# A change to a kernel

A Trainium2 kernel in raw Bass. Each change is traced through the code before it is run; then its result is given, and at the end why.

## The inputs

From the reference program:

~~~python
kernel_name = 'mk_lm_tower_d1_tok_ids256_r4_e03eda'
~~~

The reference program's inputs, by name, type and shape:

~~~text
x: int32 [4, 512]
mask_BSS_b0_1: bool [4, 512, 512]
fside_BSS_rel_dist: float32 [4, 512, 512]
L0_tok_atom_embed: float32 [100, 64]
L0_tok_neighbor_embed: float32 [100, 64]
L0_tok_w_rd: float32 [64]
L0_tok_w1: float32 [128, 64]
L0_tok_b1: float32 [64]
L0_tok_gamma: float32 [64]
L0_tok_beta: float32 [64]
L0_tok_w2: float32 [64, 64]
L0_tok_b2: float32 [64]
L0_attn_pos_phases: float32 [4096, 32]
L0_attn_window_deltas: float32 [5]
L0_attn_mc_w: float32 [64, 64]
L0_attn_mc_b: float32 [64]
L0_attn_hop_w1: float32 [96, 64]
L0_attn_hop_b1: float32 [64]
L0_attn_hop_w2: float32 [64, 132]
L0_attn_hop_b2: float32 [132]
L0_attn_cpe_w: float32 [64, 32]
L0_attn_cpe_b: float32 [32]
L0_attn_ve_w: float32 [64, 64]
L0_attn_ve_b: float32 [64]
L0_attn_kce_w: float32 [64, 64]
L0_attn_kce_b: float32 [64]
L0_attn_ksk_w1: float32 [128, 64]
L0_attn_ksk_b1: float32 [64]
L0_attn_ksk_w2: float32 [64, 32]
L0_attn_ksk_b2: float32 [32]
L0_attn_sg_w1: float32 [64, 32]
L0_attn_sg_b1: float32 [32]
L0_attn_sg_w2: float32 [32, 1]
L0_attn_sg_b2: float32 [1]
L0_attn_ln_g: float32 [64]
L0_attn_ln_b: float32 [64]
L0_attn_out_w: float32 [64, 64]
L0_attn_out_b: float32 [64]
L0_ffn_Wg: float32 [64, 8]
L0_ffn_bg: float32 [8]
L0_ffn_W1: float32 [8, 64, 128]
L0_ffn_b1: float32 [8, 128]
L0_ffn_W2: float32 [8, 128, 64]
L0_ffn_b2: float32 [8, 64]
~~~

## The kernel

This version passes the check below. Parts that the changes do not touch are left out, as marked.

~~~python
from contextlib import ExitStack
import numpy as np
import concourse.bass as bass
from concourse import mybir
F32 = mybir.dt.float32
F32R = mybir.dt.float32r
BF16 = mybir.dt.bfloat16
U8 = mybir.dt.uint8
I8 = mybir.dt.int8
I32 = mybir.dt.int32
ALU = mybir.AluOpType
ACT = mybir.ActivationFunctionType
AX_X = mybir.AxisListType.X
P = 128
B, L, D = 4, 512, 64
NG, NH_ = 2, 2
NC = L // P
ATOMS = 100
PH, H, W = 32, 4, 5
E, HID = 8, 128
SGH = 32
EPS = 1e-5
BIG = 2.0 ** 100
PI = float(np.float32(np.pi))
TWO_PI = 6.283185
C1 = 6.28125
C2 = float(2 * np.pi - 6.28125)
ROUND = 1.5 * 2.0 ** 23
MASK_ROWS = 32
BIAS_AT, MASK_AT = D, D + MASK_ROWS
HB = 4
VK = 2 * (2 * D + PH)
EARLY = [("atom_T1", D + 1, ATOMS), ("neigh_T", D, ATOMS), ("w1a_b1", D + 1, D), ("w1b", D, D),
         ("w_rd", D, 1), ("part_id", P, 1), ("gamma", P, 1), ("beta", P, 1), ("w2_bd", P, P),
         ("b2_rows", P, D), ("ident", P, P), ("tri", P, P), ("half_ones", P, NH_)]
FOLD = [("pp_tok", P, NC * PH), ("deltas", P, W), ("kce_T_bd", P, P), ("ksk1c_bd", P, P), ("ksk1c_dup", D, P),
        ("kce_b", D, 1), ("ksk_b1", P, 1), ("vk_bd", P, VK), ("vk_b", P, VK), ("ln_g", P, 1), ("out_bd", P, P),
        ("ln_b", D, P), ("out_w", D, D), ("out_b", P, D)]
LATE = [("pp_T", PH, L), ("hop1x_bd", P, P), ("hop1p", PH, P), ("hop_b1", P, 1), ("ksk1x_bd", P, P),
        ("sg1_bd", P, 2 * SGH), ("sg_b1", 2 * SGH, 1), ("sg2_bd", 2 * SGH, 2), ("sg_b2", P, 1),
        ("ksk2_bd", P, 2 * PH), ("ksk_b2", P, PH), ("hop2c_bd", P, 2 * P), ("hop_b2c", P, P),
        ("hop2w_bd", P, 2 * H), ("hop_b2w", P, H)]
FFN = [("wg_bd", P, 2 * E), ("bg", P, E), ("e_w1", P, E * HID), ("e_w2", P, E * D), ("e_b2", P, D),
       ("tie", P, E)]
ORDER = ("T0 T0 T0 T1 T0 T1 T0 T0 T1 T0 T1 P0 P0 T1 P0 T1 Q0 P0 T1 W0 P0 Q0 P1 Q0 Q0 P1 Q0 Q0 Q0 Q0 P1 C0 P1 "
         "P1 C0 Q1 C0 Q1 C0 C0 Q1 C0 C0 Q1 C0 C0 X0 Q1 X0 Q1 X0 C1 Q1 X0 X0 Q1 C1 X0 C1 X0 C1 X0 C1 X0 C1 X0 "
         "C1 X0 C1 X0 C1 X0 X0 X1 X0 X0 X1 X0 X0 X0 X1 X0 X0 X0 X1 X0 X0 X1 X1 X1 X1 X1 X0 X1 X1 X1 X1 X1 X1 "
         "X1 X1 X1 X1 X1 X1 X1 X1 X1 X1").split()
def follow(stages):
    running = {}
    for name in ORDER:
        if name not in running:
            running[name] = stages[name[0]](int(name[1]))
        next(running[name])
def offsets(table):
    at, out = 0, {}
    for name, rows, cols in table:
        out[name] = (rows, at, at + cols)
        at += cols
    return out, at
def tower(nc, ids, dist, mask, early, folded, late, ffn, mrows, out):
    early_at, early_n = offsets(EARLY)
# ... lines 63 to 65 left out
    with ExitStack() as ctx:
        def sb(name, shape, dt=F32):
            return ctx.enter_context(nc.sbuf_tensor(name, shape, dt))
        def sem(name):
            return ctx.enter_context(nc.semaphore(name))
        bank = [ctx.enter_context(nc.psum_tensor(f"bank{i}", [P, 512], F32)) for i in range(8)]
# ... lines 72 to 74 left out
        fold_sb = sb("fold_sb", [P, fold_n])
        def view(tile, table):
            return {k: tile[0:r, a:b] for k, (r, a, b) in table.items()}
        K = view(early_sb, early_at) | view(late_sb, late_at) | view(ffn_sb, ffn_at) | view(fold_sb, fold_at)
        ones = sb("ones", [P, 512])
# ... lines 80 to 89 left out
        NA = NC * PH + W
# ... lines 91 to 151 left out
        state = dist_flat[:, 3072:3072 + 3 * P].rearrange("p (c d) -> p c d", d=P)
        comb = dist_flat[:, 3584:4096].rearrange("p (c f d) -> p c f d", f=NH_, d=D)
        cc_t = dist_flat[:, 4608:5120]
        t_c = dist_flat[:, 5120:7168].rearrange("p (g t q) -> p g t q", g=NG, t=8)
        th = dist_flat[:, 7168:8192].rearrange("p (t q) -> p t q", t=8)
        h3 = sb("h3", [P, NG, NC, NH_, D])
        xhl = sb("xhl", [P, 8, D + P], F32R)
        x2 = hc
        x2_t = sb("x2_t", [P, L])
        xp1 = [sb(f"xp1_{g}", [P, 8 * P], F32R) for g in range(NG)]
        xp2 = [sb(f"xp2_{g}", [P, 8 * P], F32R) for g in range(NG)]
        score = sb("score", [P, 8, E])
        sel = sb("sel", [P, 8, E])
# ... lines 165 to 167 left out
        rest_in = mask_flat[:, 0:1024]
        picked = slice(MASK_AT, MASK_AT + MASK_ROWS)
        hid = sb("hid", [P, HB, 512])
        y_t = proj[:, 3:5]
        early_in, ids_in, fold_in, late_in, ffn_in = [sem(n + "_in") for n in ("early", "ids", "fold", "late", "ffn")]
        dist_in = [sem(f"dist_in{b}") for b in range(B)]
        stored = sem("stored")
        dve_step, pool_step = sem("dve_step"), sem("pool_step")
        names = """pos_set ones_set w1_centred tables_mm tables_set ids_set spread_mm onehot_set neigh_mm neigh_set diag_off
# ... lines 177 to 183 left out
            x2_centred x2_sq x2t_mm x2t_set xhl_set xp1_mm xp1_set score_mm score_read mask_set xp2_mm xp2_set w1_hi w1_lo
            hid_mm hid_set b2_hi b2_lo y_mm y_copied yt_mm y_set""".split()
        S = {n: sem(n) for n in names}
        hid_bank = (0, 1, 3)
        x_bank = (0, 4)
        turn_bank = (6, 4)
        block = ctx.enter_context(nc.Block())
        def v8(t):
            return t.rearrange("p c f d -> p (c f) d")
        def bc(t, n):
            return t.unsqueeze(2).broadcast_to([P, t.shape[1], n])
        def bc_rows(t, n):
            return t.unsqueeze(2).broadcast_to([t.shape[0], t.shape[1], n])
        def rows_bc(t, n):
            return t.unsqueeze(1).broadcast_to([P, n, t.shape[1]])
        def b3(i):
            return bank[i][:, :].rearrange("p (t d) -> p t d", d=D)
        def pair(t, c):
            return t[:, c, :, :].rearrange("p f d -> p (f d)")
        def flat(t):
            return t.rearrange("p a b -> p (a b)")
        def values(g):
            return vk[:, g, :, 2 * D:4 * D].rearrange("p c (f d) -> p c f d", d=D)
        @block.sync
        def _(sp):
            sp.dma_start(ids_sb, ids).then_inc(ids_in, 16)
            sp.dma_start(early_sb[:, :], early).then_inc(early_in, 16)
            def load(b):
                sp.dma_start(mask_in[:, b], mask[b].rearrange("(c p) j -> p c j", p=P)).then_inc(dist_in[b], 16)
                sp.dma_start(dist_sb[:, b], dist[b].rearrange("(c p) j -> p c j", p=P)).then_inc(dist_in[b], 16)
            load(0)
            load(1)
            sp.dma_start(fold_sb[:, :], folded).then_inc(fold_in, 16)
            load(2)
            load(3)
            sp.dma_start(late_sb[:, :], late).then_inc(late_in, 16)
            sp.dma_start(ffn_sb[:, :], ffn).then_inc(ffn_in, 16)
            sp.wait_ge(S["dist_masked"], 2 * B)
            sp.dma_start(rest_in, mrows).then_inc(ffn_in, 16)
            for g in range(NG):
                for k in range(2):
                    sp.wait_ge(S["y_set"], 2 * g + k + 1)
                    for f in range(NH_):
                        sp.dma_start(out[2 * g + f, 2 * k * P:(2 * k + 2) * P].rearrange("(c p) d -> p c d", p=P),
                                     h[:, g, 2 * k:2 * k + 2, f]).then_inc(stored, 16)
            sp.wait_ge(stored, 2 * 16 * B)
        @block.gpsimd
        def _(pool):
            nc.gpsimd.iota(invpos[:, :], [[1, L]], base=1, channel_multiplier=0,
                           allow_small_or_imprecise_dtypes=True).then_inc(S["pos_set"], 1)
            nc.gpsimd.memset(ones[:, :], 1.0).then_inc(S["ones_set"], 1)
            nc.gpsimd.memset(half_pi[:, :], PI / 2).then_inc(S["ones_set"], 1)
            nc.gpsimd.memset(sq[:, :, D:D + 1], EPS).then_inc(S["ones_set"], 1)
            one = xhl[:, :, 2 * D:2 * D + MASK_ROWS].bitcast(F32)
            nc.gpsimd.memset(one[:, :, 0:1], 1.0).then_inc(S["ones_set"], 1)
            nc.gpsimd.memset(one[:, :, 1:], 0.0).then_inc(S["ones_set"], 1)
            flags = xhl[:, :, 2 * D + MASK_ROWS:].bitcast(F32)
            nc.gpsimd.memset(flags[:, :, 2 * E:2 * E + 1], 1.0).then_inc(S["ones_set"], 1)
            nc.gpsimd.memset(flags[:, :, 2 * E + 1:], 0.0).then_inc(S["ones_set"], 1)
            def token(g):
                for f in range(NH_):
                    b = 2 * g + f
                    pool.wait_ge(dist_in[b], 32)
                    for c in range(NC):
                        diag = mask_sb[:, b, c, c * P:(c + 1) * P].bitcast(I8)
                        nc.gpsimd.affine_select(out=diag, in_=diag, compare_op=ALU.not_equal, fill=0.0, base=0,
                                                pattern=[[-1, P]], channel_multiplier=1).then_inc(S["diag_off"], 1)
                    yield
                yield
                yield
                yield
                yield
                if g == 0:
                    pool.wait_ge(S["trig_set"], 2)
                    for n in range(NG):
                        for f in range(NH_):
                            for k, trig in ((0, ang_cos), (1, ang_sin)):
                                dst = feat[:, n, 1, :, k * PH:(k + 1) * PH].rearrange("p (c f) q -> p c f q", f=2)[:, :, f]
# ... lines 262 to 264 left out
            def project(g):
# ... lines 266 to 268 left out
                pool.wait_ge(S["xt_mm"], g + 1)
                nc.gpsimd.tensor_tensor(v8(x[:, g]), v8(h[:, g]), v8(x[:, g]), ALU.add).then_inc(pool_step, 1)
                pool.wait_ge(pool_step, g + 1)
                nc.gpsimd.tensor_tensor(v8(x[:, g]), v8(x[:, g]), rows_bc(row_bias[:, :], 8),
                                        ALU.add).then_inc(S["hx_set"], 1)
                yield
                yield
                pool.wait_ge(S["vk_set"], NC * (g + 1))
                pool.wait_ge(S["gate_set"], g + 1)
                gate2 = gate[:, g].rearrange("p (c f) -> p c f", f=2).unsqueeze(3).broadcast_to([P, NC, NH_, D])
                nc.gpsimd.tensor_tensor(values(g), values(g), gate2, ALU.mult).then_inc(S["values_set"], 1)
                yield
# ... lines 281 to 310 left out
            def chunks(g):
                for _ in range(9):
                    yield
            def weights(g):
                yield
            def experts(g):
                for _ in range(25):
                    yield
            follow({"T": token, "P": project, "Q": queries, "C": chunks, "W": weights, "X": experts})
        @block.scalar
        def _(act):
            def token(g):
# ... lines 323 to 325 left out
                nc.scalar.copy(neigh[:, 2 * g:2 * g + 2].rearrange("p b c d -> p (b c) d"),
                               b3(5 if g == 0 else 7)).then_inc(S["neigh_set"], 1)
                if g == 0:
                    yield
                yield
                act.wait_ge(S["h1_mm"], g + 1)
                if g:
                    act.wait_ge(S["h1t_mm"], g)
                nc.scalar.copy(h1_t[:, :], bank[4][:, :]).then_inc(S["h1_copied"], 1)
                yield
                act.wait_ge(S["h1t_mm"], g + 1)
# ... lines 337 to 346 left out
                act.wait_ge(S["x_centred"], g + 1)
                nc.scalar.activation(sq[:, :, 0:D], v8(hc[:]), ACT.Square, scale=D ** -0.5).then_inc(S["x_sq"], 1)
                yield
                if g == 0:
# ... lines 351 to 356 left out
            def project(g):
                act.wait_ge(late_in, 16)
                act.wait_ge(S["xt_mm"], g + 1)
                if g:
                    act.wait_ge(S["vk_mm"], NC * g)
                    act.wait_ge(S["ksk_mm"], g)
                nc.scalar.copy(x_t[:, :], bank[0][:, :]).then_inc(S["xt_set"], 1)
                yield
                act.wait_ge(S["hop_mm"], g + 1)
# ... lines 366 to 392 left out
            def queries(g):
# ... lines 394 to 398 left out
                for k in range(2):
                    for n, src, bias, scale in ((3, kph[:, g, k], None, TWO_PI / 2), (2, kph_abs[:, k], half_pi, -TWO_PI / 2)):
                        ins = nc.scalar.activation(feat[:, g, k, :, n * PH:(n + 1) * PH], src, ACT.Sin, scale=scale,
                                                   **({"bias": bias[:, :]} if bias is not None else {}))
                    ins.then_inc(S["k_feat"], 1)
                yield
# ... lines 405 to 419 left out
            def chunks(g):
                for k in range(2):
                    act.wait_ge(S["ktr_mm"], 2 * g + k + 1)
                    if g:
                        act.wait_ge(S["out_mm"], NC * g)
                    nc.scalar.copy(k_t[:, 2 * k:2 * k + 2].rearrange("p c f i -> p (c f i)"),
                                   bank[4 + k][:, :]).then_inc(S["ktr_set"], 1)
                yield
                for k in range(2):
                    act.wait_ge(S["qtr_mm"], 2 * g + k + 1)
                    nc.scalar.copy(q_t[:, 2 * k:2 * k + 2].rearrange("p c f i -> p (c f i)"),
                                   bank[6 + k][:, :]).then_inc(S["qtr_set"], 1)
                yield
# ... lines 433 to 440 left out
                nc.scalar.activation(sq_c[:, :], bank[7][:, :], ACT.Square, scale=D ** -0.5).then_inc(S["comb_sq"], 1)
                nc.scalar.copy(cc_t[:, :], bank[7][:, :]).then_inc(S["cct_set"], 1)
                yield
                yield
                yield
            def weights(g):
                act.wait_ge(ffn_in, 32)
                nc.scalar.copy(eb2[picked, 0:D], K["e_b2"][picked, :]).then_inc(S["b2_hi"], 1)
                nc.scalar.copy(w1lo[:, :], rest_in).then_inc(S["w1_hi"], 1)
                nc.scalar.copy(w1hi[:, :], K["e_w1"]).then_inc(S["w1_hi"], 1)
                yield
            def experts(g):
                act.wait_ge(S["x2_centred"], g + 1)
                nc.scalar.activation(sq[:, :, 0:D], v8(x2[:]), ACT.Square, scale=D ** -0.5).then_inc(S["x2_sq"], 1)
                act.wait_ge(S["x2t_mm"], g + 1)
                nc.scalar.copy(x2_t[:, :], bank[x_bank[g]][:, :]).then_inc(S["x2t_set"], 1)
                yield
                yield
                for k in range(2):
                    act.wait_ge(S["xp1_mm"], 2 * g + k + 1)
                    nc.scalar.copy(xp1[g][:, 512 * k:512 * k + 512], bank[x_bank[g] + k][:, :]).then_inc(S["xp1_set"], 1)
                yield
                yield
                for k in range(2):
                    act.wait_ge(S["xp2_mm"], 2 * g + k + 1)
                    nc.scalar.copy(xp2[g][:, 512 * k:512 * k + 512], bank[x_bank[g] + k][:, :]).then_inc(S["xp2_set"], 1)
                yield
                def copy_y(k):
                    act.wait_ge(S["y_mm"], 8 * g + 4 * k + 4)
                    if g:
                        act.wait_ge(S["yt_mm"], k + 1)
                    nc.scalar.copy(y_t[:, k], bank[2][:, :]).then_inc(S["y_copied"], 1)
                for n in range(19):
                    if n == 10:
                        copy_y(0)
                    if n < 16:
                        at = 16 * g + n
                        act.wait_ge(S["hid_mm"], at + 1)
                        if at >= HB:
                            act.wait_ge(S["y_mm"], (at - HB) // 2 + 1)
                        nc.scalar.activation(hid[:, at % HB], bank[hid_bank[at % 3]][:, :], ACT.Gelu).then_inc(S["hid_set"], 1)
                    yield
                copy_y(1)
                yield
            follow({"T": token, "P": project, "Q": queries, "C": chunks, "W": weights, "X": experts})
        @block.tensor
        def _(pe):
            ident = K["ident"]
            def fold():
                pe.wait_ge(fold_in, 16)
                nc.tensor.matmul(bank[3][:, 0:P], K["kce_T_bd"], K["ksk1c_bd"], start=True, stop=True)
                nc.tensor.matmul(bank[3][:, P:P + 1], K["ksk1c_dup"], K["kce_b"], start=True, stop=True)
                nc.tensor.matmul(bank[3][:, P + 64:P + 64 + D], K["ln_b"], K["out_w"], start=True,
                                 stop=True).then_inc(S["fold_mm"], 1)
            def token(g):
                if g == 0:
                    pe.wait_ge(S["ids_set"], 2)
                    for n in range(B):
                        nc.tensor.matmul(bank[n][0:ATOMS, :], pick_bf[:, n * ATOMS:(n + 1) * ATOMS], ids_bf[:, :],
# ... lines 500 to 508 left out
                for t in range(8):
                    at = (8 * g + t) * P
                    mm = nc.tensor.matmul(b3(5 if g == 0 else 7)[:, t], onehot[:, at:at + P], tables[:, D:2 * D],
                                          start=True, stop=True)
                mm.then_inc(S["neigh_mm"], 1)
# ... lines 514 to 517 left out
                def rows(f):
                    return bank[4][f * D:(f + 1) * D, :]
                for f in range(NH_):
                    b = 2 * g + f
                    nc.tensor.matmul(rows(f), tables[:, 0:D], onehot[:, b * L:(b + 1) * L], start=True, stop=False,
# ... lines 523 to 525 left out
                for j in range(NC):
                    for f in range(NH_):
                        b = 2 * g + f
                        if j % 2 == 0:
# ... lines 530 to 539 left out
                for c in range(NC):
                    mm = nc.tensor.transpose(bank[6][:, c * P:(c + 1) * P], h1_t[:, c * P:(c + 1) * P], ident)
                mm.then_inc(S["h1t_mm"], 1)
                yield
                pe.wait_ge(S["h1_norm"], g + 1)
                pe.wait_ge(S["f_set"], g) if g else pe.wait_ge(S["neigh_set"], 2)
                for c in range(NC):
                    mm = nc.tensor.transpose(bank[7][:, c * P:(c + 1) * P], pair(hn, c), ident)
# ... lines 548 to 577 left out
                def joint(c, i):
                    nc.tensor.matmul(bank[i][:, 0:VK], x_t[:, c * P:(c + 1) * P], K["vk_bd"], start=True,
                                     stop=True).then_inc(S["vk_mm"], 1)
# ... lines 581 to 599 left out
                def center(k, i):
                    for c in (0, 1):
                        mm = nc.tensor.matmul(bank[i][:, c * 256:(c + 1) * 256],
                                              hop_g[:, (2 * k + c) * P:(2 * k + c + 1) * P], K["hop2c_bd"],
                                              start=True, stop=True)
                    mm.then_inc(S["center_mm"], 1)
# ... lines 606 to 617 left out
                nc.tensor.matmul(bank[0][:, 0:8], K["tri"], gate[:, g], start=True, stop=True)
# ... lines 619 to 623 left out
            def queries(g):
                for _ in range(8):
                    yield
            def chunks(g):
                pe.wait_ge(S["k_feat"], 2 * g + 2)
                pe.wait_ge(S["kang_set"], 8)
                if g == 0:
                    pe.wait_ge(S["h_set"], NG)
                pe.wait_ge(S["h3_set"], g) if g else pe.wait_ge(S["h1_copied"], NG)
                if g:
                    pe.wait_ge(S["var_read"], g)
# ... lines 635 to 645 left out
                else:
                    pe.wait_ge(S["h1_norm"], NG)
                    pe.wait_ge(S["f_set"], NG)
                for k in range(2):
                    for t in range(4):
# ... lines 651 to 667 left out
                def chunk_state(c):
                    pe.wait_ge(S["state_set"], 3 * g + c) if c else pe.wait_ge(S["qtr_set"], 2 * g + 1)
                    if c == 0:
                        pe.wait_ge(S["values_set"], g + 1)
                    nc.tensor.matmul(bank[6][0:D, 0:P], feat[:, g, 1, 2 * c, 0:D], vk[:, g, c, 0:P], start=True, stop=True)
                    for f in range(NH_):
                        mm = nc.tensor.matmul(bank[6][D:P, f * D:(f + 1) * D], feat[:, g, 1, 2 * c + f, D:P],
                                              values(g)[:, c, f], start=True, stop=True)
                    mm.then_inc(S["state_mm"], 1)
                def out_rows(c, f):
                    return bank[7][f * D:(f + 1) * D, c * P:(c + 1) * P]
# ... lines 679 to 707 left out
                    mm = nc.tensor.matmul(bank[4][:, c * NH_:(c + 1) * NH_], sq_c[:, c * P:(c + 1) * P], K["half_ones"],
                                          start=True, stop=True)
# ... lines 710 to 717 left out
            def weights(g):
                yield
            def experts(g):
                i = x_bank[g]
                pe.wait_ge(S["x2_centred"], g + 1)
                if g == 0:
                    pe.wait_ge(S["gate_read"], NG)
                    pe.wait_ge(S["st_set"], NG)
                for c in range(NC):
                    mm = nc.tensor.transpose(bank[i][:, c * P:(c + 1) * P], pair(x2, c), ident)
                mm.then_inc(S["x2t_mm"], 1)
                yield
                pe.wait_ge(S["x2t_set"], g + 1)
                if g == 0:
                    pe.wait_ge(S["center_set"], 2 * NG)
                for c in range(NC):
                    mm = nc.tensor.matmul(bank[i + 3][:, c * 2 * E:(c + 1) * 2 * E], x2_t[:, c * P:(c + 1) * P], K["wg_bd"],
# ... lines 735 to 739 left out
                for n in range(2):
                    for t in range(4):
                        mm = nc.tensor.transpose(bank[i + n][:, t * P:(t + 1) * P], f32[:, 4 * n + t, 0:2 * D], ident)
                    mm.then_inc(S["xp1_mm"], 1)
                yield
                yield
                pe.wait_ge(S["mask_set"], g + 1)
                for n in range(2):
                    pe.wait_ge(S["xp1_set"], 2 * g + n + 1)
                    for t in range(4):
                        mm = nc.tensor.transpose(bank[i + n][:, t * P:(t + 1) * P], f32[:, 4 * n + t, D:D + P], ident)
                    mm.then_inc(S["xp2_mm"], 1)
                yield
# ... lines 753 to 756 left out
                def hidden(n):
                    k, e = n // E, n % E
                    if n == 0:
                        pe.wait_ge(S["xp2_set"], 2 * g + 1)
                    if n == E or (n == 1 and g == 0):
                        pe.wait_ge(S["xp2_set"], 2 * g + 2)
                    if n >= 3 or g:
                        pe.wait_ge(S["hid_set"], 16 * g + n - 2)
                    o = bank[hid_bank[(16 * g + n) % 3]][:, :]
                    toks = slice(k * 512, (k + 1) * 512)
                    nc.tensor.matmul(o, w1hi[:, e * HID:(e + 1) * HID], xp1[g][:, toks], start=True, stop=False)
                    nc.tensor.matmul(o, w1lo[:, e * HID:(e + 1) * HID], xp2[g][:, toks], start=False,
                                     stop=True).then_inc(S["hid_mm"], 1)
                def back(n):
                    k, e = n // E, n % E
                    at = 16 * g + n
                    if e == 0:
                        if g or k:
                            pe.wait_ge(S["y_copied"], 2 * g + k)
                        pe.wait_ge(S["b2_lo"], 1)
                        nc.tensor.matmul(bank[2][:, :], eb2[picked, :], xp2[g][picked, k * 512:(k + 1) * 512],
                                         start=True, stop=False)
                    pe.wait_ge(S["hid_set"], at + 2)
                    for j in range(2):
                        mm = nc.tensor.matmul(bank[2][j * D:(j + 1) * D, :], K["e_w2"][:, (e + j) * D:(e + j + 1) * D],
                                              hid[:, (at + j) % HB], start=False, stop=(e == E - 2))
                    mm.then_inc(S["y_mm"], 1)
                def turn(k):
                    pe.wait_ge(S["y_copied"], 2 * g + k + 1)
                    if g == 0:
                        pe.wait_ge(S["state_set"], 3 * NG)
                        pe.wait_ge(S["score_read"], NG)
                    for c in range(4):
                        mm = nc.tensor.transpose(bank[turn_bank[g] + k][:, c * P:(c + 1) * P], y_t[:, k, c * P:(c + 1) * P], ident)
                    mm.then_inc(S["yt_mm"], 1)
                for n in range(19):
                    if n < 16:
                        hidden(n)
                    if n >= 3 and n % 2:
                        back(n - 3)
                    if g and n == 12:
                        turn(0)
                    yield
                if g == 0:
                    turn(0)
                turn(1)
                yield
            follow({"T": token, "P": project, "Q": queries, "C": chunks, "W": weights, "X": experts})
        @block.vector
        def _(dve):
            steps = [0]
            def link(ins):
                steps[0] += 1
                ins.then_inc(dve_step, 1)
                dve.wait_ge(dve_step, steps[0])
            def magnitude(dst, src):
                return nc.vector.tensor_scalar(dst.bitcast(I32), src.bitcast(I32), 0x7FFFFFFF, None, ALU.bitwise_and)
            def rsqrt(out_ap, n, source=rs_v):
                v, a, u, y = source[:, 0:n], rs_a[:, 0:n], rs_u[:, 0:n], rs_y[:, 0:n]
                link(nc.vector.tensor_scalar(y.bitcast(I32), v.bitcast(I32), -0.5, float(0x5F3759DF), ALU.mult, ALU.add))
                link(nc.vector.tensor_tensor(a, y, y, ALU.mult))
                link(nc.vector.tensor_tensor(u, a, v, ALU.mult))
                link(nc.vector.tensor_scalar(a, u, 0.375, -1.25, ALU.mult, ALU.add))
                link(nc.vector.tensor_tensor(a, a, u, ALU.mult))
                link(nc.vector.scalar_tensor_tensor(out=y, in0=a, scalar=1.875, in1=y, op0=ALU.add, op1=ALU.mult))
                link(nc.vector.tensor_tensor(a, y, y, ALU.mult))
                link(nc.vector.scalar_tensor_tensor(out=a, in0=a, scalar=-0.5, in1=v, op0=ALU.mult, op1=ALU.mult))
                link(nc.vector.scalar_tensor_tensor(out=out_ap, in0=a, scalar=1.5, in1=y, op0=ALU.add, op1=ALU.mult))
            def variance(squares):
                link(nc.vector.tensor_reduce(rs_v[:, 0:8], squares[:, :, :], AX_X, ALU.add))
            def centre(dst, src, done):
                link(nc.vector.tensor_reduce(st_sum[:, :], src, AX_X, ALU.add))
                nc.vector.scalar_tensor_tensor(out=dst, in0=bc(st_sum[:, :], D), scalar=-1.0 / D, in1=src,
                                               op0=ALU.mult, op1=ALU.add).then_inc(S[done], 1)
            def tok_tables():
                dve.wait_ge(S["pos_set"], 1)
# ... lines 833 to 835 left out
                dve.wait_ge(early_in, 16)
                nc.vector.tensor_copy(pick_bf.rearrange("k (b a) -> k b a", b=B), bc_rows(K["ident"][0:B, 0:B], ATOMS)).then_inc(S["ids_set"], 1)
                nc.vector.tensor_reduce(w_mean[:, 0:1], K["w1a_b1"], AX_X, ALU.add)
                link(nc.vector.tensor_reduce(w_mean[0:D, 1:2], K["w1b"], AX_X, ALU.add))
                link(nc.vector.tensor_scalar(w_mean[:, 0:1], w_mean[:, 0:1], -1.0 / D, None, ALU.mult))
                link(nc.vector.tensor_scalar(w_mean[0:D, 1:2], w_mean[0:D, 1:2], -1.0 / D, None, ALU.mult))
                nc.vector.tensor_scalar(w1ac[:, :], K["w1a_b1"], w_mean[:, 0:1], None, ALU.add).then_inc(S["w1_centred"], 1)
                nc.vector.tensor_scalar(w1bc[:, :], K["w1b"], w_mean[0:D, 1:2], K["w_rd"], ALU.add,
                                        ALU.mult).then_inc(S["w1_centred"], 1)
                for n in range(4):
                    dve.wait_ge(S["spread_mm"], n + 1)
                    nc.vector.tensor_scalar(onehot[:, n * 512:(n + 1) * 512], bank[n][0:ATOMS, :],
                                            K["part_id"][0:ATOMS, :], None, ALU.is_equal).then_inc(S["onehot_set"], 1)
                dve.wait_ge(S["tables_mm"], 1)
                nc.vector.tensor_copy(tables[:, :], bank[6][0:ATOMS, 0:2 * D]).then_inc(S["tables_set"], 1)
            def mask_batch(b):
                dve.wait_ge(dist_in[b], 32)
                dve.wait_ge(S["diag_off"], NC * (b + 1))
                for k in range(2):
                    rows = slice(2 * k, 2 * k + 2)
                    nc.vector.tensor_tensor(dist_sb[:, b, rows], dist_sb[:, b, rows], mask_sb[:, b, rows],
                                            ALU.mult).then_inc(S["dist_masked"], 1)
# ... lines 858 to 874 left out
            def folded_weights():
                for wide in (K["vk_bd"], K["vk_b"]):
                    blocks = wide[:, 0:4 * D].rearrange("p (k d) -> p k d", d=D)
                    link(nc.vector.tensor_reduce(vk_mean[:, :], blocks, AX_X, ALU.add))
                    link(nc.vector.tensor_scalar(vk_mean[:, :], vk_mean[:, :], -1.0 / D, None, ALU.mult))
                    link(nc.vector.tensor_tensor(blocks, blocks, bc(vk_mean[:, :], D), ALU.add))
                nc.vector.tensor_scalar(outw_g[:, :], K["out_bd"], K["ln_g"], None, ALU.mult)
                dve.wait_ge(S["fold_mm"], 1)
                nc.vector.tensor_tensor(row_bias[:, :], bank[3][:, P + 64:P + 64 + D], K["out_b"],
                                        ALU.add).then_inc(S["fused_set"], 1)
                nc.vector.tensor_tensor(ksk_bias[:, :], bank[3][:, P:P + 1], K["ksk_b1"], ALU.add)
                nc.vector.tensor_copy(wk_bd[:, :], bank[3][:, 0:P]).then_inc(S["fold_set"], 1)
            def token(g):
# ... lines 888 to 898 left out
                rsqrt(st_r[:, :], 8)
                nc.vector.tensor_tensor(v8(hn[:]), b3(6), bc(st_r[:, :], D), ALU.mult).then_inc(S["h1_norm"], 1)
                yield
                yield
                dve.wait_ge(S["h2_mm"], g + 1)
                nc.vector.tensor_tensor(v8(h[:, g]), b3(5), rows_bc(K["b2_rows"], 8), ALU.add).then_inc(S["h_set"], 1)
                dve.wait_ge(S["h_set"], g + 1)
                centre(v8(hc[:]), v8(h[:, g]), "x_centred")
# ... lines 907 to 909 left out
                rsqrt(st_r[:, :], 8)
                nc.vector.tensor_tensor(v8(x[:, g]), v8(hc[:]), bc(st_r[:, :], D), ALU.mult).then_inc(S["x_set"], 1)
                yield
            def project(g):
# ... lines 914 to 922 left out
                def joint(c, i):
                    dve.wait_ge(S["vk_mm"], NC * g + c + 1)
                    nc.vector.tensor_tensor(vk[:, g, c], bank[i][:, 0:VK], K["vk_b"], ALU.add).then_inc(S["vk_set"], 1)
# ... lines 926 to 929 left out
                nc.vector.tensor_tensor(zg[:, g, 0:32].rearrange("p (t h) -> p t h", h=H),
                                        bank[1][:, 0:32].rearrange("p (t h) -> p t h", h=H), rows_bc(K["hop_b2w"], 8), ALU.add)
                nc.vector.tensor_scalar(zg[:, g, 32:40], bank[1][:, 32:40], K["sg_b2"], None, ALU.add).then_inc(S["zg_set"], 1)
                joint(2, 3)
                joint(3, 0)
# ... lines 935 to 948 left out
            def queries(g):
# ... lines 950 to 997 left out
                for k in range(2):
# ... lines 999 to 1006 left out
                    link(nc.vector.tensor_scalar(thn[:, tiles], th[:, tiles], 2 * ROUND, 2 * ROUND, ALU.add, ALU.subtract))
                    nc.vector.tensor_tensor(th[:, tiles], th[:, tiles], thn[:, tiles], ALU.subtract).then_inc(S["th_set"], 1)
                    dve.wait_ge(S["th_set"], 2 * g + k + 1)
                    magnitude(thn[:, tiles], th[:, tiles]).then_inc(S["tha_set"], 1)
                    yield
                dve.wait_ge(S["mag_set"], g + 1)
# ... lines 1013 to 1030 left out
            def chunks(g):
                tri2 = K["tri"].unsqueeze(1).broadcast_to([P, 2, P])
                def masked(c):
                    at = g * NC + c
                    for k in range(2):
                        dve.wait_ge(S["s_mm"], 2 * at + k + 1)
                        if at >= 2:
                            dve.wait_ge(S["out_mm"], at - 1)
                        nc.vector.tensor_tensor(s_m[:, c % 2, k], bank[4 + k][:, 0:2 * P].rearrange("p (f l) -> p f l", f=2),
                                                tri2, ALU.mult).then_inc(S["s_masked"], 1)
                def chunk_state(c):
                    dve.wait_ge(S["state_mm"], 3 * g + c + 1)
                    if c == 0:
                        if g:
                            dve.wait_ge(S["out_mm"], NC * g)
                        nc.vector.tensor_copy(state[:, 0], bank[6][:, 0:P]).then_inc(S["state_set"], 1)
                    else:
                        dve.wait_ge(S["state_set"], 3 * g + c)
                        nc.vector.tensor_tensor(state[:, c], bank[6][:, 0:P], state[:, c - 1],
                                                ALU.add).then_inc(S["state_set"], 1)
# ... lines 1051 to 1059 left out
                dve.wait_ge(S["var_mm"], g + 1)
                nc.vector.tensor_scalar(rs_v[:, 0:8], bank[4][:, 0:8], EPS, None, ALU.add).then_inc(S["var_read"], 1)
                dve.wait_ge(S["var_read"], g + 1)
                rsqrt(st_c[:, :], 8)
                yield
                dve.wait_ge(S["attn_mm"], g + 1)
                link(nc.vector.tensor_tensor(v8(comb[:]), b3(5), bc(st_c[:, :], D), ALU.mult))
                dve.wait_ge(S["hx_set"], g + 1)
                nc.vector.tensor_tensor(v8(h3[:, g]), v8(comb[:]), v8(x[:, g]), ALU.add).then_inc(S["h3_set"], 1)
                yield
            def weights(g):
                dve.wait_ge(S["b2_hi"], 1)
                nc.vector.tensor_tensor(eb2[picked, D:2 * D], K["e_b2"][picked, :], eb2[picked, 0:D].bitcast(F32),
                                        ALU.subtract).then_inc(S["b2_lo"], 1)
                dve.wait_ge(S["w1_hi"], 1)
                nc.vector.tensor_tensor(w1lo[0:MASK_AT, :], rest_in[0:MASK_AT, :], w1lo[0:MASK_AT, :].bitcast(F32),
                                        ALU.subtract).then_inc(S["w1_lo"], 1)
                yield
            def experts(g):
                dve.wait_ge(S["h3_set"], g + 1)
                centre(v8(x2[:]), v8(h3[:, g]), "x2_centred")
                yield
                dve.wait_ge(S["x2_sq"], g + 1)
                variance(sq)
                rsqrt(st_r[:, :], 8)
                dve.wait_ge(S["x2t_mm"], g + 1)
                link(nc.vector.tensor_tensor(v8(x2[:]), v8(x2[:]), bc(st_r[:, :], D), ALU.mult))
                if g:
                    dve.wait_ge(S["xp2_mm"], 2 * g)
                link(nc.vector.tensor_copy(xhl[:, :, D:2 * D], v8(x2[:])))
                nc.vector.tensor_tensor(xhl[:, :, 0:D], v8(x2[:]), xhl[:, :, D:2 * D].bitcast(F32),
                                        ALU.subtract).then_inc(S["xhl_set"], 1)
                yield
                yield
                dve.wait_ge(S["score_mm"], g + 1)
                nc.vector.tensor_tensor(score[:], bank[x_bank[g] + 3][:, 0:64].rearrange("p (t e) -> p t e", e=E),
                                        bc(st_r[:, :], E), ALU.mult).then_inc(S["score_read"], 1)
                dve.wait_ge(S["score_read"], g + 1)
                link(nc.vector.tensor_tensor(score[:], score[:], rows_bc(K["bg"], 8), ALU.add))
                chosen = [sel, sel2]
                for k in range(2):
                    link(nc.vector.tensor_reduce(best[:, :], score[:], AX_X, ALU.max))
                    link(nc.vector.tensor_tensor(chosen[k][:], score[:], bc(best[:, :], E), ALU.is_equal))
                    link(nc.vector.tensor_tensor(chosen[k][:], chosen[k][:], rows_bc(K["tie"], 8), ALU.mult))
                    link(nc.vector.tensor_reduce(best[:, :], chosen[k][:], AX_X, ALU.max))
                    link(nc.vector.tensor_tensor(chosen[k][:], rows_bc(K["tie"], 8), bc(best[:, :], E), ALU.is_equal))
                    if k == 0:
                        link(nc.vector.scalar_tensor_tensor(out=score[:], in0=sel[:], scalar=-3.0e38, in1=score[:],
                                                            op0=ALU.mult, op1=ALU.add))
                flags = xhl[:, :, 2 * D + MASK_ROWS:]
                link(nc.vector.tensor_tensor(flags[:, :, E:2 * E], sel[:], sel2[:], ALU.add))
                nc.vector.tensor_scalar(flags[:, :, 0:E], flags[:, :, E:2 * E].bitcast(F32), -1.0,
                                        1.0, ALU.mult, ALU.add).then_inc(S["mask_set"], 1)
                yield
                yield
                def output(k):
                    dve.wait_ge(S["yt_mm"], 2 * g + k + 1)
                    yt = bank[turn_bank[g] + k][:, :].rearrange("p (c j d) -> p j c d", j=2, d=D)
                    tiles = slice(4 * k, 4 * k + 4)
                    link(nc.vector.tensor_tensor(v8(h[:, g])[:, tiles], yt[:, 1], v8(h3[:, g])[:, tiles], ALU.add))
                    nc.vector.tensor_tensor(v8(h[:, g])[:, tiles], yt[:, 0], v8(h[:, g])[:, tiles],
                                            ALU.add).then_inc(S["y_set"], 1)
                for n in range(-1, 18):
                    if g and n == 12:
                        output(0)
                    yield
                if g == 0:
                    output(0)
                output(1)
                yield
            follow({"T": token, "P": project, "Q": queries, "C": chunks, "W": weights, "X": experts})
def kernel(x, mask_BSS_b0_1, fside_BSS_rel_dist, L0_tok_atom_embed, L0_tok_neighbor_embed, L0_tok_w_rd, L0_tok_w1,
           L0_tok_b1, L0_tok_gamma, L0_tok_beta, L0_tok_w2, L0_tok_b2, L0_attn_pos_phases, L0_attn_window_deltas,
           L0_attn_mc_w, L0_attn_mc_b, L0_attn_hop_w1, L0_attn_hop_b1, L0_attn_hop_w2, L0_attn_hop_b2, L0_attn_cpe_w,
           L0_attn_cpe_b, L0_attn_ve_w, L0_attn_ve_b, L0_attn_kce_w, L0_attn_kce_b, L0_attn_ksk_w1, L0_attn_ksk_b1,
           L0_attn_ksk_w2, L0_attn_ksk_b2, L0_attn_sg_w1, L0_attn_sg_b1, L0_attn_sg_w2, L0_attn_sg_b2, L0_attn_ln_g,
           L0_attn_ln_b, L0_attn_out_w, L0_attn_out_b, L0_ffn_Wg, L0_ffn_bg, L0_ffn_W1, L0_ffn_b1, L0_ffn_W2, L0_ffn_b2):
    import concourse.bacc as bacc
    from concourse.bass_utils import run_bass_kernel_spmd
    f = np.float32
    arr = lambda t: np.asarray(t)
    row = lambda t: np.tile(arr(t)[None, :], (P, 1))
    col = lambda t, n=1: np.tile(arr(t).reshape(-1), n)[:, None]
    def bd(w):
        w = arr(w)
        o = np.zeros((2 * w.shape[0], 2 * w.shape[1]), f)
        o[:w.shape[0], :w.shape[1]] = w
        o[w.shape[0]:, w.shape[1]:] = w
        return o
    def pack(table, parts):
        at, n = offsets(table)
        o = np.zeros((P, n), f)
        for name, (rows, a, b) in at.items():
            o[:rows, a:b] = parts[name]
        return o
    w1, ksk1, hop1 = arr(L0_tok_w1), arr(L0_attn_ksk_w1), arr(L0_attn_hop_w1)
    hop2 = arr(L0_attn_hop_w2).reshape(D, H, PH + 1)
    hopb2 = arr(L0_attn_hop_b2).reshape(H, PH + 1)
    pp = arr(L0_attn_pos_phases)[:L]
    twice = lambda w: np.concatenate([arr(w), arr(w)], axis=1)
    early = pack(EARLY, {
        "atom_T1": np.concatenate([arr(L0_tok_atom_embed).T, np.ones((1, ATOMS), f)]),
        "neigh_T": arr(L0_tok_neighbor_embed).T,
        "w1a_b1": np.concatenate([w1[:D], arr(L0_tok_b1)[None, :]]), "w1b": w1[D:], "w_rd": col(L0_tok_w_rd),
        "part_id": np.arange(P, dtype=f)[:, None], "gamma": col(L0_tok_gamma, 2), "beta": col(L0_tok_beta, 2),
        "w2_bd": bd(L0_tok_w2), "b2_rows": row(L0_tok_b2), "ident": np.eye(P, dtype=f),
        "tri": np.triu(np.ones((P, P), f)),
        "half_ones": (np.arange(P)[:, None] // D == np.arange(NH_)[None, :]).astype(f)})
    parts = {
        "pp_T": pp.T, "pp_tok": pp.reshape(NC, P, PH).transpose(1, 0, 2).reshape(P, NC * PH),
        "deltas": row(L0_attn_window_deltas), "hop1x_bd": bd(hop1[:D]), "hop1p": twice(hop1[D:]),
        "hop_b1": col(L0_attn_hop_b1, 2), "ksk1x_bd": bd(ksk1[:D]), "kce_T_bd": bd(arr(L0_attn_kce_w).T),
        "ksk1c_bd": bd(ksk1[D:]), "ksk1c_dup": twice(ksk1[D:]), "kce_b": col(L0_attn_kce_b),
        "ksk_b1": col(L0_attn_ksk_b1, 2),
        "vk_bd": np.concatenate([bd(L0_attn_mc_w), bd(L0_attn_ve_w), bd(L0_attn_cpe_w)], axis=1),
        "vk_b": row(np.concatenate([arr(t) for t in (L0_attn_mc_b, L0_attn_mc_b, L0_attn_ve_b, L0_attn_ve_b,
                                                     L0_attn_cpe_b, L0_attn_cpe_b)])),
        "sg1_bd": bd(L0_attn_sg_w1), "sg_b1": col(L0_attn_sg_b1, 2), "sg2_bd": bd(L0_attn_sg_w2),
        "sg_b2": col(L0_attn_sg_b2, P), "ksk2_bd": bd(L0_attn_ksk_w2), "ksk_b2": row(L0_attn_ksk_b2),
        "hop2c_bd": bd(hop2[:, :, :PH].reshape(D, P)), "hop_b2c": row(hopb2[:, :PH].reshape(P)),
        "hop2w_bd": bd(hop2[:, :, PH]), "hop_b2w": row(hopb2[:, PH]),
        "ln_g": col(L0_attn_ln_g, 2), "out_bd": bd(L0_attn_out_w), "ln_b": np.tile(col(L0_attn_ln_b), (1, P)),
        "out_w": arr(L0_attn_out_w), "out_b": row(L0_attn_out_b)}
    folded, late = pack(FOLD, parts), pack(LATE, parts)
    e_w1 = arr(L0_ffn_W1).transpose(1, 0, 2).reshape(D, E * HID)
    e_b2 = np.zeros((P, D), f)
    e_b2[MASK_AT + E:MASK_AT + 2 * E] = arr(L0_ffn_b2)
    ffn = pack(FFN, {
        "wg_bd": bd(L0_ffn_Wg), "bg": row(L0_ffn_bg), "e_w1": np.tile(e_w1, (2, 1)),
        "e_w2": arr(L0_ffn_W2).transpose(1, 0, 2).reshape(HID, E * D), "e_b2": e_b2,
        "tie": np.tile(np.arange(E, 0, -1, dtype=f)[None, :], (P, 1))})
    mrows = np.zeros((P, E, HID), f)
    mrows[0:D] = arr(L0_ffn_W1).transpose(1, 0, 2)
    mrows[BIAS_AT] = mrows[MASK_AT + 2 * E] = arr(L0_ffn_b1)
    mrows[MASK_AT + np.arange(E), np.arange(E)] = -BIG
    dist_t = np.ascontiguousarray(arr(fside_BSS_rel_dist).transpose(0, 2, 1))
    mask_t = np.ascontiguousarray(arr(mask_BSS_b0_1).transpose(0, 2, 1)).view(np.int32)
# ... lines 1197 to 1199 left out
    args = [nc.dram_tensor(f"in_{k}", a.shape, mybir.dt.from_np(a.dtype), kind="ExternalInput").ap()
            for k, a in arrays.items()]
    out = nc.dram_tensor("out", (B, L, D), F32, kind="ExternalOutput").ap()
# ... lines 1203 to 1206 left out
~~~

## The check

Each version is built for the chip and then run in the instruction-level simulator with its race detector on. The run must end, and the outputs must be finite and agree with the reference within bounds. A version can fail by a data race, a semaphore race, a deadlock, NaN or inf, wrong values, a read of memory that it has not written, or a refusal by the build. The simulator fills memory that was never written with NaN and refuses most reads of bytes that still belong to an earlier tile.

## Change 1, to the kernel above

~~~diff
--- before.py
+++ after.py
@@ -32,7 +32,7 @@
 VK = 2 * (2 * D + PH)
 EARLY = [("atom_T1", D + 1, ATOMS), ("neigh_T", D, ATOMS), ("w1a_b1", D + 1, D), ("w1b", D, D),
          ("w_rd", D, 1), ("part_id", P, 1), ("gamma", P, 1), ("beta", P, 1), ("w2_bd", P, P),
-         ("b2_rows", P, D), ("ident", P, P), ("tri", P, P), ("half_ones", P, NH_)]
+         ("b2_rows", P, D), ("ident", P, P), ("tri", P, P), ("half_ones", P, NH_), ("ident2", P, D)]
 FOLD = [("pp_tok", P, NC * PH), ("deltas", P, W), ("kce_T_bd", P, P), ("ksk1c_bd", P, P), ("ksk1c_dup", D, P),
         ("kce_b", D, 1), ("ksk_b1", P, 1), ("vk_bd", P, VK), ("vk_b", P, VK), ("ln_g", P, 1), ("out_bd", P, P),
         ("ln_b", D, P), ("out_w", D, D), ("out_b", P, D)]
@@ -222,11 +222,16 @@
             sp.dma_start(rest_in, mrows).then_inc(ffn_in, 16)
             for g in range(NG):
                 for k in range(2):
-                    sp.wait_ge(S["y_set"], 2 * g + k + 1)
-                    for f in range(NH_):
-                        sp.dma_start(out[2 * g + f, 2 * k * P:(2 * k + 2) * P].rearrange("(c p) d -> p c d", p=P),
-                                     h[:, g, 2 * k:2 * k + 2, f]).then_inc(stored, 16)
-            sp.wait_ge(stored, 2 * 16 * B)
+                    if g == 0 or k == 0:
+                        sp.wait_ge(S["y_set"], 2 * g + k + 1)
+                        for f in range(NH_):
+                            sp.dma_start(out[2 * g + f, 2 * k * P:(2 * k + 2) * P].rearrange("(c p) d -> p c d", p=P),
+                                         h[:, g, 2 * k:2 * k + 2, f]).then_inc(stored, 16)
+            for c in (2, 3):
+                sp.wait_ge(S["y_set"], c + 2)
+                for f in range(NH_):
+                    sp.dma_start(out[NG + f, c * P:(c + 1) * P], h[:, 1, c, f]).then_inc(stored, 16)
+            sp.wait_ge(stored, 16 * (2 * B + 2))
         @block.gpsimd
         def _(pool):
             nc.gpsimd.iota(invpos[:, :], [[1, L]], base=1, channel_multiplier=0,
@@ -469,7 +474,11 @@
                     act.wait_ge(S["y_mm"], 8 * g + 4 * k + 4)
                     if g:
                         act.wait_ge(S["yt_mm"], k + 1)
-                    nc.scalar.copy(y_t[:, k], bank[2][:, :]).then_inc(S["y_copied"], 1)
+                    if g and k:
+                        for cols in (slice(0, 256), slice(256, 512)):
+                            nc.scalar.copy(y_t[:, k, cols], bank[2][:, cols]).then_inc(S["y_copied"], 1)
+                    else:
+                        nc.scalar.copy(y_t[:, k], bank[2][:, :]).then_inc(S["y_copied"], 1)
                 for n in range(19):
                     if n == 10:
                         copy_y(0)
@@ -787,7 +796,13 @@
                         pe.wait_ge(S["state_set"], 3 * NG)
                         pe.wait_ge(S["score_read"], NG)
                     for c in range(4):
-                        mm = nc.tensor.transpose(bank[turn_bank[g] + k][:, c * P:(c + 1) * P], y_t[:, k, c * P:(c + 1) * P], ident)
+                        if g and k and c == 2:
+                            mm.then_inc(S["yt_mm"], 1)
+                            pe.wait_ge(S["y_copied"], 2 * g + k + 2)
+                            pe.wait_ge(S["y_set"], 2)
+                        i = turn_bank[g] + k if c < 2 or not (g and k) else turn_bank[0]
+                        mm = nc.tensor.matmul(bank[i][:, c * D:(c + 1) * D], y_t[:, k, c * P:(c + 1) * P],
+                                              K["ident2"], start=True, stop=True)
                     mm.then_inc(S["yt_mm"], 1)
                 for n in range(19):
                     if n < 16:
@@ -1113,12 +1128,15 @@
                 yield
                 yield
                 def output(k):
-                    dve.wait_ge(S["yt_mm"], 2 * g + k + 1)
-                    yt = bank[turn_bank[g] + k][:, :].rearrange("p (c j d) -> p j c d", j=2, d=D)
-                    tiles = slice(4 * k, 4 * k + 4)
-                    link(nc.vector.tensor_tensor(v8(h[:, g])[:, tiles], yt[:, 1], v8(h3[:, g])[:, tiles], ALU.add))
-                    nc.vector.tensor_tensor(v8(h[:, g])[:, tiles], yt[:, 0], v8(h[:, g])[:, tiles],
-                                            ALU.add).then_inc(S["y_set"], 1)
+                    done = 2 * g + k + 1
+                    halves = ((0, 2), (2, 4)) if g and k else ((0, 4),)
+                    for a, b in halves:
+                        dve.wait_ge(S["yt_mm"], done)
+                        done += 1
+                        i = turn_bank[g] + k if a == 0 else turn_bank[0]
+                        yt = bank[i][:, 0:4 * D].rearrange("p (t d) -> p t d", d=D)[:, a:b]
+                        nc.vector.tensor_tensor(v8(h[:, g])[:, 4 * k + a:4 * k + b], yt, v8(h3[:, g])[:, 4 * k + a:4 * k + b],
+                                                ALU.add).then_inc(S["y_set"], 1)
                 for n in range(-1, 18):
                     if g and n == 12:
                         output(0)
@@ -1164,7 +1182,8 @@
         "part_id": np.arange(P, dtype=f)[:, None], "gamma": col(L0_tok_gamma, 2), "beta": col(L0_tok_beta, 2),
         "w2_bd": bd(L0_tok_w2), "b2_rows": row(L0_tok_b2), "ident": np.eye(P, dtype=f),
         "tri": np.triu(np.ones((P, P), f)),
-        "half_ones": (np.arange(P)[:, None] // D == np.arange(NH_)[None, :]).astype(f)})
+        "half_ones": (np.arange(P)[:, None] // D == np.arange(NH_)[None, :]).astype(f),
+        "ident2": np.tile(np.eye(D, dtype=f), (2, 1))})
     parts = {
         "pp_T": pp.T, "pp_tok": pp.reshape(NC, P, PH).transpose(1, 0, 2).reshape(P, NC * PH),
         "deltas": row(L0_attn_window_deltas), "hop1x_bd": bd(hop1[:D]), "hop1p": twice(hop1[D:]),
~~~

### Trace

1. The hunks in order.
   - EARLY gains `("ident2", P, D)`, so `early_sb` grows by 64 fp32 columns at its end.
   - SP: the g=1, k=1 store becomes four stores, for c=2,3 and f=0,1, waiting on `y_set` at c+2. The final wait on `stored` becomes 16*(2*B+2).
   - ACT `copy_y`: for g=1, k=1 there are two half copies of bank 2, each incrementing `y_copied`.
   - PE `turn`: the transposes become matmuls against `ident2`, writing 64-column slots. For g=1, k=1 tiles 2,3 go to bank 6, with an extra `yt_mm` increment and waits on `y_copied` and `y_set`.
   - DVE `output`: one add in place of two. For g=1, k=1 it is two adds, on banks 5 and 6.
   - Host: `ident2` is `np.tile(np.eye(D), (2, 1))`.

2. Who writes `ident2`? `pack` writes a [128, 64] array into `o[:128, a:b]`, with the range from the same `offsets(EARLY)`. `view(early_sb, early_at)` exposes it. `sp.dma_start(early_sb[:, :], early)` fills it in the same transfer as `ident`. The allocation of `early_sb` is in left-out lines. The tables and one-hot values that PE consumes descend from DVE work after `dve.wait_ge(early_in, 16)`, so PE reaches `turn` well after the load. Growth is 256 B per partition; the full space total cannot be formed.

3. Is the new product the right value? `back` puts expert e+j in partitions j*64..j*64+63 of bank 2. `matmul` computes lhsT.T @ rhs, so out[token, d] = y_t[d, token] + y_t[64+d, token]. The old code transposed and then added yt[:,1] and yt[:,0] to h3. The sum is the same apart from rounding order. Zeros in `ident2` multiply finite GELU-based sums, so no NaN comes from them.

4. Operand legality: the stationary operand is y_t [128, 128], the moving operand [128, 64], the output [128, 64] in one bank. The definition of `proj` is left out. Its slice `y_t` was already transposed against fp32 `ident`, and elsewhere F32R data is bitcast to F32 for transposes, which points to fp32 here. Each slot has `start=True, stop=True`. The Trainium skill's PSUM page says a first matmul clears only bits over the bank, not data, so slot 0's result survives slot 1's start. No slot accumulates across instructions after another slot's start.

5. `y_copied` values: g=0 gives 1, 2; g=1 k=0 gives 3; g=1 k=1 gives 4 and 5. `turn` for g=1, k=1 waits for 2+1+1=4, transforms c=0 and 1 (columns 0:256, exactly the first half copy), then waits for 2+1+2=5 before c=2,3 (columns 256:512). `back` waits 2g+k for g or k nonzero: 1, 2, 3. Those values still mean the same whole copies. The split copies are last, so nothing later miscounts.

6. Can a half copy overwrite a y_t being read? `act.wait_ge(S["yt_mm"], k + 1)` with k=1 requires `yt_mm` at 2, which is g=0's `turn(1)`. Both halves follow that wait on the same engine. Bank 2 is complete at `y_mm` 16, and PE writes nothing more to it.

7. `yt_mm` values: g=0 gives 1, 2; g=1 k=0 gives 3. For g=1, k=1 the branch at c==2 attaches an increment to `mm` from c=1, giving 4, before PE's new waits. The end attaches one to c=3's matmul, giving 5. Matmuls complete in program order, so 4 covers c=0 and 1. DVE waits `done`=4 and then 5. These match.

8. Bank 5 for c=0,1: its last earlier reader is ACT's `xp2` copy of bank `x_bank[1]+1`. PE already waited for `xp2_set` at 2g+2=4 in `hidden`, which closes reuse.

9. Bank 6 for c=2,3: does DVE still read g=0's results there? g=0's `output(0)` reads bank 6 and raises `y_set` to 1; `output(1)` raises it to 2. `pe.wait_ge(S["y_set"], 2)` sits before the first bank-6 write. Could g=1's `output(0)` supply one of those counts? It waits for `yt_mm` 3, and it stands at X1 n=12 on DVE. In ORDER, X0 is exhausted before the closing run of X1 entries that reaches it, and SP's numbering needs the same order. The count is sound. Bank 7 serves g=0 k=1 and g=1's score, untouched.

10. Bank conflict within the split: PE writes bank 6 while DVE may read bank 5 columns 0:128, which are different banks. ACT's second half copy reads bank 2 while PE writes bank 5. No pair shares a bank. DVE then reads bank 6 columns 128:256, which c=2,3 wrote through `c * D`. For g=0 the slots 0:256 are all written before `yt_mm`.

11. Removed `link`: formerly the second add read `h` written by the first. Now one add reads PSUM and h3 and writes `h`, with no intermediate. h3 was ordered by `dve.wait_ge(S["h3_set"], g + 1)`. The `steps` counter falls with the removed increments, since both are inside `link`. Earlier Pool reads of h are behind DVE's `hx_set` wait.

12. Stores: `y_set` goes 1, 2, 3, 4, 5. SP waits 1, 2, 3, then c+2 = 4 for c=2 and 5 for c=3. Tiles 4,5 of v8 are c=2 with f=0,1; tiles 6,7 are c=3. Target `out[NG + f, c*P:(c+1)*P]` is batches 2,3, rows 256:384 and 384:512. Source `h[:, 1, c, f]` is [128, 64]. DVE's second add writes c=3 while DMA reads c=2: disjoint bytes. DMA count is 4+2+4=10, so 160 equals 16*(8+2).

13. Cycle search: PE's last `turn` needs `y_copied` 5 (ACT, needing only `y_mm` 16 and `yt_mm` 2) and `y_set` 2 (DVE, needing `yt_mm` 2). DVE's first final add needs `yt_mm` 4, already issued ahead of PE's waits. No cycle appears. Local names `i` and `mm` are assigned before use on every path; at c==2 `mm` exists.

14. Weighing: no fault is found. The riskiest new access is PE's write to bank 6 for c=2,3, closed by `pe.wait_ge(S["y_set"], 2)`. Residual doubt lies in left-out allocations and the dtype of `proj`. The forecast is that the version should pass.

Verdict before the run: it passes the check (chance of passing: 91 in 100).

### Result

The version passed the check.

## Why change 1 passed

A near version failed with a data race:

~~~text
PsumBankConflict: PSUM bank conflict (core 0): DVE READ(bank5) and the earlier PE WRITE(bank5) both use PSUM bank 5, partitions 0-31, and nothing orders them: the earlier instruction is PE instruction #433 and engine DVE is only synchronized with PE instructions through #431.
Prior Instruction I-1086 :  PE Matmult out=[dt.float32@bank5_set+192:[[512, 128], [1, 64]]] in=[dt.float32@early_sb_set+782:[[846, 128], [1, 64]], dt.float32@proj_set+2432:[[2560, 128], [1, 128]]] start_tensor_calc=True stop_tensor_calc=True tile_size=(128, 128) tile_position=(0, 0)  update:S[yt_mm]++1
[cut]
~~~

From that version to this one:

~~~diff
--- before.py
+++ after.py
@@ -800,5 +800,7 @@
                             mm.then_inc(S["yt_mm"], 1)
                             pe.wait_ge(S["y_copied"], 2 * g + k + 2)
-                        mm = nc.tensor.matmul(bank[turn_bank[g] + k][:, c * D:(c + 1) * D], y_t[:, k, c * P:(c + 1) * P],
+                            pe.wait_ge(S["y_set"], 2)
+                        i = turn_bank[g] + k if c < 2 or not (g and k) else turn_bank[0]
+                        mm = nc.tensor.matmul(bank[i][:, c * D:(c + 1) * D], y_t[:, k, c * P:(c + 1) * P],
                                               K["ident2"], start=True, stop=True)
                     mm.then_inc(S["yt_mm"], 1)
@@ -1132,5 +1134,6 @@
                         dve.wait_ge(S["yt_mm"], done)
                         done += 1
-                        yt = bank[turn_bank[g] + k][:, 0:4 * D].rearrange("p (t d) -> p t d", d=D)[:, a:b]
+                        i = turn_bank[g] + k if a == 0 else turn_bank[0]
+                        yt = bank[i][:, 0:4 * D].rearrange("p (t d) -> p t d", d=D)[:, a:b]
                         nc.vector.tensor_tensor(v8(h[:, g])[:, 4 * k + a:4 * k + b], yt, v8(h3[:, g])[:, 4 * k + a:4 * k + b],
                                                 ALU.add).then_inc(S["y_set"], 1)
~~~

The place most likely to break is the last `turn`, g=1, k=1. It releases `yt_mm` at 4 after c=0 and 1, so DVE reads those slots while PE continues with c=2 and 3.

In the near version all four slots lay in `bank[turn_bank[g] + k]`, bank 5. Its message names the PE matmul #433 writing bank 5 at offset 192, the c=3 slot (3*64), against a DVE read of bank 5. DVE was synchronized only through #431, likely c=1. The columns are disjoint, but the PSUM page states that a different address in the same bank and quadrant still collides. That rule and the message agree, and they decide the case.

Here `i = turn_bank[g] + k if c < 2 or not (g and k) else turn_bank[0]` sends c=2 and 3 to bank 6, and `output` picks the same bank for a=2. Bank 6 was last read by g=0's `output(0)`. `pe.wait_ge(S["y_set"], 2)` comes before the new write, and DVE reaches g=1's first `output` only after both g=0 outputs, so the count cannot come from elsewhere. The second read waits for `yt_mm` 5. In the original kernel one `yt_mm` increment followed all four transposes, so no read overlapped them.

On a chip. No chip run of this version is shown, and a pass in the simulator leaves that open.

The trace in hindsight. The forecast was right. Step 10 decided it: bank 5 is read while bank 6 is written, with step 9 closing the reuse of bank 6 by `y_set` 2. The recounts hold: `y_copied` 5, `yt_mm` 5, `y_set` 5, and ten stores giving 160. In ORDER the last X0 follows nine X1 entries, and g=1's `output(0)` is in DVE's nineteenth X1 turn. Steps 2 and 4 leaned on left-out allocations. The message prints `proj_set` and `early_sb_set` as float32, with `ident2` at column 782 of 846, which settles the dtype doubt, and the pass settles the space doubt in the build.

To carry over. When a completion increment is split so that a reader starts while TensorE still writes, check that the remaining writes use another PSUM bank (or at least another quadrant), since disjoint columns do not help. Then check that the substitute bank's last reader is waited for.
